# A change to a kernel

A Trainium2 kernel in raw Bass. Each change is traced through the code before it is run; then its result is given, and at the end why.

## The inputs

From the reference program:

~~~python
kernel_name = 'mk_xattn_ffn_d2_seqx_r8_3b5448'
~~~

The reference program's inputs, by name, type and shape:

~~~text
x: float32 [4, 256, 512]
ctx_4096: float32 [4, 1601, 512]
L0_xattn_Wq_d: float32 [512, 64]
L0_xattn_W_qk: float32 [64, 512]
L0_xattn_Wkv_d: float32 [512, 32]
L0_xattn_Wv_u: float32 [32, 512]
L0_ffn_weight_q: int32 [512, 512]
L0_ffn_scale: float32 [512, 4]
L0_ffn_zero_point: float32 [512, 4]
L0_ffn_bias: float32 [512]
L1_xattn_Wq: float32 [1536, 512]
L1_xattn_Wk: float32 [384, 512]
L1_xattn_Wv: float32 [384, 512]
L1_xattn_Wo: float32 [512, 1536]
L1_ffn_W: float32 [512, 512]
L1_ffn_b: float32 [512]
L1_ffn_A: float32 [512, 32]
L1_ffn_Bmat: float32 [32, 512]
L1_ffn_LiMEs: float32 [8, 32]
~~~

## The kernel

This version passes the check below. Parts that the changes do not touch are left out, as marked.

~~~python
from contextlib import ExitStack
import concourse.bass as bass
from concourse import mybir
F32 = mybir.dt.float32
F32R = mybir.dt.float32r
I32 = mybir.dt.int32
ALU = mybir.AluOpType
ACT = mybir.ActivationFunctionType
AX = mybir.AxisListType.X
ds = bass.ds
P = 128
BANK = 512
B, T, D = 4, 256, 512
NC = 1601
DC = D // P
TT = T // P
EPS = 1e-5
H0, HD0, LQ = 16, 32, 64
# ... lines 19 to 22 left out
NG = H0 // G
GC = G * T
QT = GC // P
R, NE = 32, 8
WK = KV1 * HD1
WV = WK + HD0
L1 = T
NK = T + NC
KT0, KT1 = -(-NC // P), -(-NK // P)
# ... lines 32 to 37 left out
class Chain:
    def __init__(self, engine, sem, per, b=0):
        self.engine, self.sem, self.n = engine, sem, 0
        self.base = b * per + ONE if per else 0
    def mark(self, ins):
        self.n += 1
        ins.then_inc(self.sem, 1)
    def link(self, ins):
        self.mark(ins)
        self.engine.wait_ge(self.sem, self.base + self.n)
def norm_stats(dve, chain, x, st, mv, between=lambda: None):
# ... lines 49 to 54 left out
def norm_root(engine, chain, mv, v, t, u, y, pause=lambda: None):
# ... lines 56 to 76 left out
def norm_apply(dve, chain, out, x, mv, y, between=lambda: None):
# ... lines 78 to 84 left out
def layernorm(dve, chain, out, x, st, mv, v, t, u, y, pause=lambda: None, between=lambda: None):
# ... lines 86 to 93 left out
def build(nc, A, out):
# ... lines 95 to 98 left out
    cv_scr = nc.dram_tensor("cv_scr", (B, P, KT0, HD0), F32, kind="Internal").ap()
# ... lines 100 to 103 left out
    with ExitStack() as ctx:
        def sb(name, shape, dt=F32):
            return ctx.enter_context(nc.sbuf_tensor(name, shape, dt))
        ident = sb("ident", [P, P])
        negid = sb("negid", [QT, QT])
        ps = ctx.enter_context(nc.psum_tensor("ps", [P, 8 * BANK], F32))
        ln = {n: sb(f"ln_{n}", s) for n, s in
              (("st", [P, TT, 6]), ("mv", [P, TT, 2]), ("v", [P, TT]), ("t", [P, TT]), ("u", [P, TT]), ("y", [P, TT]))}
        w1T = sb("w1T", [P, DC, D])
        home = [sb(f"home{i}", [P, n], F32R) for i, n in enumerate((NK + 1, 2 * GC, NK + 1))]
        key0 = sb("key0", [HD1 + QT, NK + 1], F32R)
        stored = {n: ctx.enter_context(nc.semaphore(n)) for n in
# ... lines 116 to 132 left out
def context_products(nc, A, ident, negid, ps, ln, home, key0, stored, wkvh, wkvl, wqh, wql, w0T, w1T, bias0, wqd, wvu, wqk, cq, cql, ast0,
                     k_scr, v_scr, cst_scr, cv_scr, wo_scr):
    SIZES = [3 * P, 3 * P, 3 * P, NC - 9 * P]
    TILES = [3, 3, 3, 4]
    NP = len(SIZES)
    N = B * NP
# ... lines 139 to 147 left out
    with ExitStack() as ctx:
        def sb(name, shape, dt=F32):
            return ctx.enter_context(nc.sbuf_tensor(name, shape, dt))
        def sem(name):
            return ctx.enter_context(nc.semaphore(name))
# ... lines 153 to 158 left out
        cn = sb("cn", [P, 2, 4, C0])
# ... lines 160 to 177 left out
        product = sem("group_product")
        w_small, xa_in, xa_done, step_a = sem("w_small_loaded"), sem("xa0_in"), sem("xa0_ready"), sem("dve_step0")
# ... lines 180 to 184 left out
        c_st = [stored[f"c_stored{i}"] for i in range(2)]
        o_st = [sem(f"wo_stored{i}") for i in range(2)]
        block = ctx.enter_context(nc.Block())
        def bank(i, n=BANK):
            return ps[:, i * BANK:i * BANK + n]
# ... lines 190 to 232 left out
        at, count = {}, {"act": 0, "dve": 0}
# ... lines 234 to 242 left out
        def read(g):
            return done[last_reader(g)], at[g][1]
        def rows_in(n, t):
            return min(P, SIZES[n % NP] - t * P)
# ... lines 247 to 255 left out
        def _(sp):
# ... lines 257 to 271 left out
            def load(n):
                b, p = divmod(n, NP)
# ... lines 274 to 276 left out
                sp.dma_start(cnat[:, n % 2, 0:3, :], A["ctx_4096"][b, r0:r0 + 3 * P].rearrange("(a p) d -> p a d", p=P))\
                    .then_inc(ctx_in[n % 2], 16)
                if TILES[p] == 4:
                    if n >= NP:
                        sp.wait_ge(tp, DC * (n - NP + 1))
                    sp.dma_start(ctail[0:rows_in(n, 3), :], A["ctx_4096"][b, r0 + 3 * P:NC])\
# ... lines 283 to 295 stand in the diff
                    sp.dma_start(w0i[:, :, :], A["L0_ffn_weight_q"].rearrange("(a p) i -> p a i", p=P)).then_inc(w_0, 16)
                    sp.dma_start(w0s[:, :, :], A["L0_ffn_scale"].rearrange("(a p) i -> p a i", p=P)).then_inc(w_0, 16)
                    sp.dma_start(w0z[:, :, :], A["L0_ffn_zero_point"].rearrange("(a p) i -> p a i", p=P)).then_inc(w_0, 16)
                elif n == 2:
                    sp.dma_start(wqd[:, :, :], A["L0_xattn_Wq_d"].rearrange("(c p) n -> p c n", p=P)).then_inc(w_small, 16)
                elif n == 6:
                    sp.wait_ge(cs_st, 16 * NP)
                    sp.dma_start(key0[0:HD1, 0:NC].bitcast(F32), cst_scr[0]).then_inc(key_in, 16)
                elif n == 7:
                    sp.wait_ge(w_deq, DC)
                    sp.dma_start(bias0[:, :], A["L0_ffn_bias"].rearrange("(a n) -> a n", a=1).to_broadcast([P, D]))\
                        .then_inc(w_small, 16)
                    sp.wait_ge(*turned(("w", TURNS.rindex("0"))))
                    for half in range(2):
                        for r in range(3):
                            sp.dma_start(wqk_in[half * LQ:(half + 1) * LQ, :, r * HD0:(r + 1) * HD0],
                                         A["L0_xattn_W_qk"].rearrange("l (h e) -> l h e", e=HD0)).then_inc(w_qk, 16)
                elif n == 4:
                    sp.wait_ge(const, 5)
                    for h in range(2):
                        for c in range(2):
                            sp.dma_start(wvu[64 * h:64 * h + HD0, c:2 * NG:2, h, 0:HD0], up[:, h, :, c, :])\
                                .then_inc(w_small, 16)
# ... lines 319 to 325 left out
            for n in range(N):
# ... lines 327 to 330 left out
                for j in range(KB):
                    r0 = L1 + p * 3 * P
                    sp.wait_ge(*read(("k", n, j)))
# ... lines 334 to 337 left out
                if n == 8:
                    sp.wait_ge(wqk_lo, 1)
                    sp.dma_start(xa[:, :, :], A["x"][0].rearrange("(t p) d -> p t d", p=P)).then_inc(xa_in, 16)
                for w in weights_of(n + 1):
                    load_w(w)
                for t in range(TILES[p]):
                    sp.wait_ge(*read(("v", n, t)))
                    for w in weights_of(n)[t:t + 1]:
                        kind, i = turn_of(w)
                        if kind == "o":
                            r, kv = divmod(i, KV1)
                            sp.wait_ge(*read(("w", w)))
# ... lines 350 to 364 left out
        def _(pool):
# ... lines 366 to 381 left out
        def _(pe):
            def open_bank(g):
                n = at[g][0]
                if n >= 4:
                    pe.wait_ge(*read(order[n - 4]))
                return bank_of(g)
            def turn(n):
# ... lines 389 to 391 left out
                pe.wait_ge(ctx_in[s], 16 * sum(1 + (TILES[m % NP] == 4) for m in range(s, n + 1, 2)))
# ... lines 393 to 427 left out
            def values_of(n, t):
# ... lines 429 to 438 left out
                mm.then_inc(product, 1)
            def turn_c(n):
                out = open_bank(("c", n))
                for t in range(TILES[n % NP]):
                    pe.wait_ge(*read(("v", n, t)))
# ... lines 444 to 446 left out
                mm.then_inc(product, 1)
            def turn_x(half):
# ... lines 449 to 454 left out
                mm.then_inc(product, 1)
            def latent_queries():
                out = open_bank(("cq",))
                pe.wait_ge(*read(("x", 1)))
                pe.wait_ge(w_small, 16 * 6)
# ... lines 460 to 463 left out
                mm.then_inc(product, 1)
            def latent_keys(hp):
                out = open_bank(("a", hp))
                if hp == 0:
                    pe.wait_ge(*read(("cq",)))
# ... lines 469 to 471 left out
                mm.then_inc(product, 1)
            def first_max(i):
                out = open_bank(("m", i))
                if i == 0:
                    pe.wait_ge(const, 12)
                    pe.wait_ge(key_in, 16)
                    pe.wait_ge(*read(("a", 1)))
                j, (k0, _, k) = i // KC, cuts[i % KC]
                pe.matmul(out[:, 0:k], ast0[0:HD1, j * P:(j + 1) * P], key0[0:HD1, k0:k0 + k], start=True, stop=True)\
                    .then_inc(product, 1)
            def first_row():
                out = open_bank(("row",))
                pe.wait_ge(mx_done, 1)
                pe.transpose(out[0:QT, 0:P], mx[:, :], ident[:, :]).then_inc(product, 1)
# ... lines 486 to 511 left out
        def _(act):
            act.dma_start(wd[:, :, :], A["L0_xattn_Wkv_d"].rearrange("(c p) n -> p c n", p=P)).then_inc(w_d, 16)
            def piece_hi(n):
                k = SIZES[n % NP]
                if n >= 2:
                    act.wait_ge(*turned(("v", n - 2, TILES[n % NP - 2] - 1)))
                for half in range(2):
                    act.wait_ge(tp, DC * n + 2 * half + 2)
                    src = ps[:, 2 * half * BANK:(2 * half + 2) * BANK].rearrange("p (c m) -> p c m", c=2)
                    act.copy(xh[n % 2][:, 2 * half:2 * half + 2, 0:k], src[:, :, 0:k]).then_inc(xh_done, 1)
            def weight(w):
# ... lines 523 to 527 left out
                if kind == "0":
                    act.copy(w0T[:, :, i * P:(i + 1) * P], src).then_inc(done["act"], 1)
                elif kind == "o":
                    if i >= 2:
                        act.wait_ge(o_st[i % 2], 32 * (i // 2))
                    act.copy(wo_out[:, i % 2, 0, :], bank_of(("w", w))[0:HD1, :]).then_inc(w_hi, 1)
                elif kind == "q":
                    act.copy(wqh[:, :, i * P:(i + 1) * P], src).then_inc(w_hi, 1)
                else:
                    c0 = i * P if kind == "k" else WK + HD0 + i * P
                    act.copy(wkvh[:, :, c0:c0 + P], src).then_inc(w_hi, 1)
            def keys_hi(n, j):
# ... lines 540 to 542 left out
                act.copy(kst[j][:, 0, 0:SIZES[n % NP]], bank_of(("k", n, j))[:, 0:SIZES[n % NP]]).then_inc(k_hi, 1)
            def values_hi(n, t):
                m = rows_in(n, t)
# ... lines 546 to 548 left out
                act.copy(vst[0:m, 0, t, :], bank_of(("v", n, t))[0:m, HD0:WV]).then_inc(v_hi, 1)
            def c_copy(n):
                act.wait_ge(*turned(("c", n)))
# ... lines 552 to 557 stand in the diff
                        weight(g[1])
                        if g[1] == 0:
                            piece_hi(0)
                            act.wait_ge(w_d, 16)
                            act.copy(wkvh[:, :, WK:WK + HD0], wd[:, :, :]).then_inc(wd_hi, 1)
                    elif g[0] == "k":
                        keys_hi(n, g[2])
                        if g[2] == 1 and n + 1 < N:
# ... lines 566 to 573 left out
                    elif g[0] == "cq":
                        act.wait_ge(*turned(g))
                        act.copy(cq[:, :], bank_of(g)[:, 0:T]).then_inc(cq_hi, 1)
                    elif g[0] == "a":
# ... lines 578 to 581 left out
                        act.copy(ast0[0:HD1, g[1] * BANK:(g[1] + 1) * BANK], bank_of(g)[0:HD1, :]).then_inc(a_hi, 1)
                    elif g[0] == "c":
                        c_copy(g[1])
                    if g == ("k", 8, 1):
                        act.wait_ge(w_qk, 16 * 6)
                        act.copy(wqk[:, :, :], wqk_in).then_inc(wqk_hi, 1)
        @block.vector
        def _(dve):
# ... lines 590 to 604 left out
            def weight(w):
# ... lines 606 to 609 left out
                if kind == "1":
                    dve.wait_ge(*turned(("w", w)))
                    dve.tensor_copy(w1T[:, :, i * P:(i + 1) * P], src).then_inc(done["dve"], 1)
                    return
                dve.wait_ge(w_hi, split_weights(w))
                if kind == "o":
                    dve.tensor_tensor(wo_out[:, i % 2, 1, :], bank_of(("w", w))[0:HD1, :], wo_out[:, i % 2, 0, :],
                                      ALU.subtract).then_inc(done["dve"], 1)
                else:
                    c0 = {"k": i * P, "v": WK + HD0 + i * P, "q": i * P}[kind]
                    hi, lo = (wqh, wql) if kind == "q" else (wkvh, wkvl)
                    dve.tensor_tensor(lo[:, :, c0:c0 + P], src, hi[:, :, c0:c0 + P], ALU.subtract).then_inc(done["dve"], 1)
# ... lines 622 to 626 left out
            def values_lo(n, t):
# ... lines 628 to 630 left out
                if t == 0 and n >= 2:
                    dve.wait_ge(c_st[n % 2], c_stored(n - 2))
# ... lines 633 to 640 left out
            def group(n, g):
                if g[0] == "w":
                    weight(g[1])
                    if g[1] == 0:
                        piece_lo(0)
                        dve.wait_ge(wd_hi, 1)
                        dve.tensor_tensor(wkvl[:, :, WK:WK + HD0], wd[:, :, :], wkvh[:, :, WK:WK + HD0],
                                          ALU.subtract).then_inc(wd_lo, 1)
# ... lines 649 to 656 left out
                elif g[0] == "cq":
                    dve.wait_ge(cq_hi, 1)
                    dve.tensor_tensor(cql[:, :], bank_of(g)[0:LQ, 0:T], cq[0:LQ, :], ALU.subtract).then_inc(done["dve"], 1)
                elif g[0] == "a":
                    lo = ast0[2 * HD0:3 * HD0, g[1] * BANK:(g[1] + 1) * BANK]
                    dve.wait_ge(a_hi, g[1] + 1)
                    dve.tensor_tensor(lo, bank_of(g)[2 * HD0:3 * HD0, :], lo, ALU.subtract).then_inc(done["dve"], 1)
# ... lines 664 to 688 left out
def latent_attention_and_ffn(nc, A, ident, negid, ps, ln, home, key0, stored, wkvh, wkvl, wqh, wql, w0T, bias0, wqd, wvu, wqk, cq, cql, ast0,
                             cst_scr, cv_scr, q_scr, k_scr, v_scr, x_scr):
    S = B * NG
    KT = KT0
# ... lines 693 to 702 left out
    OB, M0, RB, SB = 3, 4, 4, 3
    HW = HD0 + 1
    with ExitStack() as ctx:
        def sb(name, shape, dt=F32):
            return ctx.enter_context(nc.sbuf_tensor(name, shape, dt))
        def sem(name):
            return ctx.enter_context(nc.semaphore(name))
        x = sb("x", [P, 2, TT, D])
        xn = sb("xn", [P, TT, D])
# ... lines 712 to 734 left out
        product = sem("ring_product")
# ... lines 736 to 741 left out
        def bank(i, n=BANK):
            return ps[:, i * BANK:i * BANK + n]
# ... lines 744 to 752 left out
        def beside(s):
            b, g = divmod(s, NG)
            e, f = b - 1, b + 1
            extra, tail = {LEAD + 2: [("raise", s - 1)]} if s else {5 * i + 4: [("a", 0, 4 + i)] for i in range(4)}, []
            if g == 0 and e >= 0:
                extra |= {20: [("xt", e, 0, 0)], 21: [("xt", e, 0, 1)], 23: [("a", b, 4)], 25: [("a", b, 5)],
                          27: [("a", b, 6)], 29: [("a", b, 7)]}
                tail = [("ffn", e, 0), ("ffn", e, 1)]
            if g == 1 and e >= 0:
                extra |= {18: [("xt", e, 1, 0)], 19: [("xt", e, 1, 1)], 23: [("q", e, 0)], 28: [("q", e, 1)]}
                tail = [("q", e, 2)]
            if g == 2 and e >= 0:
                extra |= {12: [("q", e, 3)], 17: [("q", e, 4)]}
                tail = [("q", e, 5)] if e < B - 2 else []
            if g == 2 and f < B:
                extra |= {20: [("xat", f, 0)], 21: [("xat", f, 1)], 24: [("cq", f)], 27: [("a", f, 0)], 30: [("a", f, 1)]}
            if g == 3 and 0 <= e < B - 2:
                extra |= {21: [("q", e, 6)], 27: [("q", e, 7)]}
                tail = [("q", e, 8), ("q", e, 9)]
            if g == 3 and f < B:
                extra |= {12: [("a", f, 2)], 16: [("a", f, 3)]}
            main, ahead = [], maxima(s + 2, 0, LEAD)
            for i in range(LEAD if s else 0, NI):
                main += extra.get(i, []) + maxima(s + 1, i, i + 1)
            return main, [("row", s + 1)] + ahead[:LEAD // 2], tail + ahead[LEAD // 2:]
# ... lines 778 to 814 left out
        at, order, count = {}, [], {"act": 0, "dve": 0}
# ... lines 816 to 823 left out
        def read(g):
            return (row_read, g[1]) if g[0] == "row" else (done[last_reader(g)], at[g][1])
# ... lines 826 to 830 left out
        def _(sp):
# ... lines 832 to 889 left out
        def _(pool):
# ... lines 891 to 919 left out
        def _(pe):
# ... lines 921 to 974 left out
            def ring_item(g):
# ... lines 976 to 978 left out
                if g[0] == "max":
                    _, s, i = g
                    (b, grp), (j, ch) = divmod(s, NG), divmod(i, len(cuts))
                    k0, _, k = cuts[ch] if s < S else next_cuts[ch]
# ... lines 983 to 1048 left out
        def _(act):
# ... lines 1050 to 1063 left out
            def ring_item(g):
                if g[0] not in ("xat", "cq", "a", "xt", "q") or g[0] == "xt" and g[2:] == (0, 1):
                    return
                src = bank_of(g)
                act.wait_ge(*turned(g))
                if g[0] == "xat":
                    act.copy(xaT[:, 2 * g[2]:2 * g[2] + 2, :], src.rearrange("p (c m) -> p c m", c=2)).then_inc(done["act"], 1)
                elif g[0] == "cq":
                    act.copy(cq[:, :], src[:, 0:T]).then_inc(cq_hi, 1)
                elif g[0] == "a":
                    act.copy(ast[g[2] // 4][0:HD1, g[2] % 4 * BANK:(g[2] % 4 + 1) * BANK], src[0:HD1, :]).then_inc(ahi, 1)
                elif g[0] == "xt":
                    dst = (xth if g[2] else xT)[:, 2 * g[3]:2 * g[3] + 2, :]
                    act.copy(dst, src.rearrange("p (c m) -> p c m", c=2)).then_inc(xth_done if g[2] else done["act"], 1)
                else:
                    _, e, u = g
                    if qkv_free(e, u):
                        act.wait_ge(q_st[u % 2], qkv_free(e, u))
                    act.copy(qst[:, u % 2, 0, 0:width(u)].bitcast(F32R), src[:, 0:width(u)]).then_inc(qhi, 1)
# ... lines 1083 to 1094 left out
        def _(dve):
            wait_context_stored(dve)
            chain_a, chain = Chain(dve, step_a, 0), Chain(dve, step_f, 0)
# ... lines 1098 to 1107 left out
            def end_norm():
                _, n, x_rows, out, chain_of, ready = waiting.pop()
# ... lines 1110 to 1120 left out
            def attended(s, src):
# ... lines 1122 to 1133 left out
                dve.wait_ge(*read(("raise", s)))
                dve.wait_ge(step_f, chain.n)
# ... lines 1136 to 1139 left out
                dve.wait_ge(step_f, chain.n)
            def ring_item(g):
# ... lines 1142 to 1144 left out
                if g[0] == "max":
                    _, s, i = g
# ... lines 1147 to 1152 left out
                    if i == NI - 1:
                        dve.wait_ge(*read(g))
# ... lines 1155 to 1170 left out
                elif g[0] == "cq":
                    dve.wait_ge(cq_hi, g[1])
                    dve.tensor_tensor(cql[:, :], src[0:LQ, 0:T], cq[0:LQ, :], ALU.subtract).then_inc(done["dve"], 1)
                elif g[0] == "a":
                    lo = ast[g[2] // 4][2 * HD0:3 * HD0, g[2] % 4 * BANK:(g[2] % 4 + 1) * BANK]
                    dve.wait_ge(ahi, 8 * g[1] + g[2] - 3)
                    dve.tensor_tensor(lo, src[2 * HD0:3 * HD0, :], lo, ALU.subtract).then_inc(done["dve"], 1)
                elif g[0] == "xt":
# ... lines 1179 to 1182 left out
                    else:
                        dve.wait_ge(xth_done, 2 * g[1] + g[3] + 1)
                        dve.tensor_tensor(xtl[:, cols, :], src.rearrange("p (c m) -> p c m", c=2), xth[:, cols, :],
                                          ALU.subtract).then_inc(done["dve"], 1)
                elif g[0] == "ffn":
                    _, e, t = g
                    xs = x[:, e % 2, t, :]
                    dve.wait_ge(*turned(g))
                    dve.tensor_tensor(xs, src, xs, ALU.add).then_inc(done["dve"], 1)
                    dve.wait_ge(*read(g))
# ... lines 1193 to 1195 left out
                else:
                    _, e, u = g
# ... lines 1198 to 1201 left out
            for g in to_read:
                ring_item(g)
# ... lines 1204 to 1207 left out
def grouped_attention(nc, A, ident, negid, ps, ln, home, key0, stored, q_scr, k_scr, v_scr, x_scr, wo_scr, sum_scr, o_scr, w1T, out):
    S = B * KV1
    KT = KT1
    keys = [P] * (KT - 1) + [NK - (KT - 1) * P]
    cuts = widths(NK, 4)
    NI = QT * len(cuts)
# ... lines 1214 to 1219 stand in the diff
    OWN = ("invert", "normal", "low")
    with ExitStack() as ctx:
        def sb(name, shape, dt=F32):
            return ctx.enter_context(nc.sbuf_tensor(name, shape, dt))
        def sem(name):
            return ctx.enter_context(nc.semaphore(name))
# ... lines 1226 to 1240 left out
        pf = sb("pf", [P, 2, BANK])
        xTs = sb("xT1", [P, 2, DC, T])
        x = sb("x1", [P, B, TT, D])
        xn = sb("xn1", [P, TT, D])
        o = sb("o1", [P, GC])
        oh = sb("o1h", [HD1, GC], F32R)
        ol = sb("o1l", [HD1, GC], F32R)
# ... lines 1248 to 1262 stand in the diff
        sc = sb("sc", [2, 4])
        dg = sb("dg", [2, 2])
        scl = sb("scl", [P, 2])
        lg = sb("lg", [P, B, NE])
        pb = sb("pb", [P, B, NE])
        top = sb("top", [P, B, NE])
        wt = sb("wt", [P, B, NE])
        r4 = sb("r4", [P, B])
        wT = sb("wT", [NE, B * P])
        sums = sb("sums", [QT, P])
        w_small, const = sem("w_small1"), sem("const1")
# ... lines 1274 to 1279 left out
        on_done, osh_done, osl_done = sem("o_normal"), sem("o_stacked_hi"), sem("o_stacked_lo")
        ring_mm, ring_done, mxr_done = sem("ring_product"), sem("ring_read"), sem("max_ready1")
        row_mm, row_done = sem("max_turned1"), sem("max_row1")
# ... lines 1283 to 1290 stand in the diff
        OB, M0, RB, SB = 3, 5, 3, 3
        def bank(i, n=BANK):
            return ps[:, i * BANK:i * BANK + n]
# ... lines 1294 to 1296 left out
        def beside(s):
            maxima = [("max", s + 1, i) for i in range(NI)] if s + 1 < S else []
            if s == 0:
                return [None] * 12 + maxima
            if s == S:
                return [("h", *LATE[0]), ("sum", s - 1, 0)] + [("out", s - 1, i) for i in range(TT * G)]
            e = (s - 1) // KV1 - 1 if s % KV1 == 1 else -1
            later = [("turn", e, 0), ("turn", e, 1), ("h", e, 0), ("h", e, 1), ("z", e, 0), ("h8", e, 0), ("dl", e, 0)] \
                if e >= 0 else [None] * 7
            later = [None if item and item[0] == "h" and item[1:] in LATE else item for item in later]
            most = maxima or [None] * NI
            own = [(kind, s - 1, 0) for kind in ("invert", "normal", "low")]
            order = most[:11] + own[:1] + most[11:13] + later[:2] + most[13:17] + [None] + most[17:19] + own[1:2] + [None] + \
                later[2:3] + most[19:22] + [None] + most[22:24] + later[3:4] + most[24:26] + later[4:6] + most[26:28] + \
                later[6:] + [None, None] + own[2:]
            for i in range(NO):
                order += [("stacked", s - 1, i)] + most[28 + 2 * i:30 + 2 * i]
# ... lines 1314 to 1320 stand in the diff
        for s in range(S + 1):
            for item in beside(s) + (last_batch() if s == S else []):
                if item and item[0] not in OWN:
                    ring[item] = len(ring)
        def xT_of(e):
            return xTs[:, e % 2, :, :] if e < B - 1 else orec[:, :].rearrange("p (c m) -> p c m", c=DC)
        def read(kind, a, i):
            return ring_done, ring[kind, a, i] + 1
# ... lines 1329 to 1331 left out
        def _(sp):
# ... lines 1333 to 1360 left out
                sp.dma_start(x[:, b, :, :].rearrange("p a d -> p (a d)"), x_scr[b]).then_inc(x_in, 16)
            wait_latents_stored(sp)
            load_v(0, 0, FIRST, v0_in)
# ... lines 1364 to 1377 stand in the diff
            load_q(1, 1)
            load_values(1)
            load_k(2, 0)
# ... lines 1381 to 1384 left out
            for s in range(S):
                if 0 < s < S - 1:
# ... lines 1387 to 1398 left out
            for n in range(B * TT):
                b, t = divmod(n, TT)
# ... lines 1401 to 1404 left out
        def _(pool):
            wait_latents_stored(pool)
            ready = Chain(pool, const, 0)
            ready.link(pool.memset(vh[:, :, :, HD1:HD1 + 1].bitcast(F32), 1.0))
# ... lines 1409 to 1415 stand in the diff
                    cols = slice(half * BANK, (half + 1) * BANK)
# ... lines 1417 to 1422 stand in the diff
                n = ring[kind, a, i]
                at = bank(M0 + n % RB)
                if n >= RB:
                    pe.wait_ge(ring_done, n - RB + 1)
                if kind == "max":
# ... lines 1428 to 1433 left out
                    k0, _, k = cuts[ch]
# ... lines 1435 to 1460 left out
                elif kind == "turn":
                    if i == 0:
                        pe.wait_ge(n_done, a + 1)
                    for c in range(2):
                        for t in range(TT):
                            mm = pe.transpose(at[:, c * T + t * P:c * T + (t + 1) * P],
                                              xn[:, t, (2 * i + c) * P:(2 * i + c + 1) * P], ident[:, :])
                elif kind == "h":
                    if i == 0:
                        pe.wait_ge(*read("turn", a, 1))
                    for c in range(DC):
# ... lines 1472 to 1486 stand in the diff
                pe.transpose(bank(M0)[0:QT, 0:P], mx[:, :], ident[:, :]).then_inc(row_mm, 1)
            def scores(s, kt, fill):
                n = s * KT + kt
# ... lines 1490 to 1505 left out
            def values(s, kt, fill):
# ... lines 1507 to 1515 left out
                for half in range(2):
                    out, cols = bank(OB + half)[0:HD1 + 1, :], slice(half * BANK, (half + 1) * BANK)
# ... lines 1518 to 1520 left out
                    pe.wait_ge(plo, 2 * n + half + 1)
                    mm = pe.matmul(out, vh[0:m, s % 2, kt, :], pl[0:m, n % 2, cols], start=False, stop=(kt == KT - 1))
                    if half == 0:
                        fill()
# ... lines 1525 to 1531 stand in the diff
                    if item and item[0] not in OWN:
                        ring_item(*item)
                if s == 0:
                    scores(0, 0, lambda: None)
                for kt in range(KT):
# ... lines 1537 to 1539 left out
                    elif s + 1 < S:
                        scores(s + 1, 0, lambda: None)
                    if s + 1 < S and kt == KT - 2:
                        max_rows(s + 1)
                    late = kt > KT - 4
                    values(s, kt, (lambda: None) if late else fill)
# ... lines 1546 to 1581 stand in the diff
            wait_latents_stored(act)
            def probs(s, kt):
                n = s * KT + kt
                if n >= 2:
                    act.wait_ge(av_mm, n - 1)
                for half in range(2):
                    src = bank((2 * n + half) % SB)[0:keys[kt], :]
                    cols = slice(half * BANK, (half + 1) * BANK)
                    act.wait_ge(s_mm, 2 * n + half + 1)
                    act.activation(ph[0:keys[kt], n % 2, cols], src, ACT.Exp, scale=S1).then_inc(phi, 1)
                    if 2 * n + half >= 2:
                        act.wait_ge(plo, 2 * n + half - 1)
                    act.activation(pf[0:keys[kt], half, :], src, ACT.Exp, scale=S1).then_inc(exp_done, 1)
# ... lines 1595 to 1600 left out
            def spread_parts(s):
                act.wait_ge(rec_out, 16 * (s + 1))
                act.dma_start(orec[0:HD1, :], sum_scr.to_broadcast([HD1, GC])).then_inc(rec_in, 16)
# ... lines 1604 to 1611 left out
            def stacked_hi(s):
# ... lines 1613 to 1615 left out
                act.copy(osh[:, :, :], os[:, :, :]).then_inc(osh_done, 1)
            probs(0, 0)
            for s in range(S):
# ... lines 1619 to 1625 left out
                if s + 1 < S:
                    probs(s + 1, 0)
                act.wait_ge(av_mm, (s + 1) * KT)
                if s:
                    act.wait_ge(o_out, 16 * s)
                for half in range(2):
# ... lines 1632 to 1641 stand in the diff
                dve.wait_ge(*read("max", s, NI - 1))
                if s > 1:
                    dve.wait_ge(row_mm, s - 1)
                dve.reduce_max(mx[:, :], pm[:, :, :], AX).then_inc(mxr_done, 1)
            def rows_of(s):
                dve.wait_ge(row_mm, s)
                shift_rows(dve, qh[s % 3][HD1:HD1 + QT, :], bank(M0)[0:QT, 0:P], negid).then_inc(row_done, 1)
            def ring_item(kind, a, i):
                n = ring[kind, a, i]
                at = bank(M0 + n % RB)
                if kind == "max" and i == 0 and a > 1:
                    dve.wait_ge(mxr_done, a - 1)
                if kind == "out":
                    dve.wait_ge(*(read("out", a, i - TT) if i >= TT else read("sum", a, 0)))
                if kind == "stacked":
                    if a % KV1:
                        dve.wait_ge(*read("stacked", a - 1, i))
                    elif i == 0:
                        dve.wait_ge(x_in, 16 * (a // KV1 + 1))
                dve.wait_ge(ring_mm, n + 1)
                if kind == "max":
                    j, ch = i // len(cuts), i % len(cuts)
                    ins = dve.reduce_max(pm[:, j, ch:ch + 1], at[:, 0:cuts[ch][1]], AX)
                elif kind == "sum":
                    ins = dve.reciprocal(rec[:, :], at[:, 0:QT])
                elif kind == "out":
                    xs = x[:, a // KV1, i % TT, :]
                    ins = dve.scalar_tensor_tensor(xs, at, rec[:, i:i + 1], xs, ALU.mult, ALU.add)
                elif kind == "stacked":
                    xs = x[:, a // KV1, i // (D // OW), i % (D // OW) * OW:(i % (D // OW) + 1) * OW]
                    ins = dve.tensor_tensor(xs, at[:, 0:OW], xs, ALU.add)
                elif kind == "turn":
                    ins = dve.tensor_copy(xT_of(a)[:, 2 * i:2 * i + 2, :], at.rearrange("p (c m) -> p c m", c=2))
# ... lines 1675 to 1681 stand in the diff
                    ins = dve.tensor_copy(dlall[:, a, :], at[:, 0:NE])
                ins.then_inc(ring_done, 1)
            chain = Chain(dve, step, 0)
            def normalise(e, pause):
                dve.wait_ge(*(read("stacked", KV1 * e + KV1 - 1, NO - 1) if e < B - 1 else read("out", S - 1, TT * G - 1)))
                layernorm(dve, chain, xn, x[:, e, :, :], ln["st"], ln["mv"], ln["v"], ln["t"], ln["u"],
                          ln["y"], pause, pause).then_inc(n_done, 1)
# ... lines 1689 to 1691 left out
            def normal_o(s):
                dve.wait_ge(rec_in, 16 * (s + 1))
                dve.tensor_tensor(o[0:HD1, :], o[0:HD1, :], orec[0:HD1, :], ALU.mult).then_inc(on_done, 1)
            def stacked_lo(s):
                dve.wait_ge(osh_done, s + 1)
                dve.tensor_tensor(osl[:, :, :], os[:, :, :], osh[:, :, :].bitcast(F32), ALU.subtract).then_inc(osl_done, 1)
            wait_latents_stored(dve)
# ... lines 1699 to 1707 stand in the diff
                    for _ in range(n):
                        item = next(items, None)
                        if item and item[0] in OWN:
                            {"invert": invert, "normal": normal_o, "low": stacked_lo}[item[0]](s - 1)
                        elif item:
                            ring_item(*item)
                if s % KV1 == 1 and s > 1:
                    normalise((s - 1) // KV1 - 1, lambda: fill(1))
                for kt in range(KT):
                    late = kt > KT - 4
                    if kt + 1 < KT:
                        fill(2)
                    if not late:
                        fill(2)
                    if s + 1 < S and kt == KT - 3:
                        max_all(s + 1)
                        rows_of(s + 1)
            dve.wait_ge(oh_done, 1)
            dve.tensor_tensor(ol[:, :], o[0:HD1, :], oh[:, :].bitcast(F32), ALU.subtract).then_inc(ol_done, 1)
# ... lines 1727 to 1732 stand in the diff
            flat = "p b e -> p (b e)"
            dve.wait_ge(ring_done, len(ring))
            for i, rows in enumerate((h8all, dlall)):
                sf = rows[:, :, :].rearrange(flat)
                link(dve.scalar_tensor_tensor(ab[:, i, :], sf, -1.0, sf, ALU.mult, ALU.max))
            dve.reduce_max(pmx[:, :], ab[:, :, :], AX).then_inc(to_pe, 1)
            dve.wait_ge(from_pe, 1)
            link(dve.reduce_max(sc[:, 0:1], bank(2)[0:2, 0:P], AX))
            link(dve.tensor_scalar(sc[:, 1:2], sc[:, 0:1], 1e-6, None, ALU.max))
# ... lines 1742 to 1748 stand in the diff
                return a.rearrange("p (b o) -> p b o", o=1).broadcast_to([P, B, NE])
            link(dve.reduce_max(r4[:, :], lg[:, :, :], AX))
            dve.tensor_tensor(lg[:, :, :], lg[:, :, :], over(r4[:, :]), ALU.subtract).then_inc(to_exp, 1)
# ... lines 1752 to 1754 left out
            link(dve.tensor_tensor(pb[:, :, :], pb[:, :, :], over(r4[:, :]), ALU.mult))
            for b in range(B):
                link(dve.max(top[:, b, :], pb[:, b, :]))
            dve.tensor_tensor(lg[:, :, :], pb[:, :, :], top[:, :, 1:2].broadcast_to([P, B, NE]), ALU.subtract)\
                .then_inc(to_exp, 1)
            dve.wait_ge(from_exp, 2)
            link(dve.tensor_scalar(wt[:, :, :], wt[:, :, :], 1.0, None, ALU.add))
            link(dve.reciprocal(wt[:, :, :], wt[:, :, :]))
            link(dve.tensor_tensor(wt[:, :, :], wt[:, :, :], pb[:, :, :], ALU.mult))
            link(dve.reduce_sum(r4[:, :], wt[:, :, :], AX))
# ... lines 1765 to 1778 stand in the diff
                dve.tensor_tensor(x[:, b, t, :], delta_bank(n), x[:, b, t, :], ALU.add).then_inc(y_done, 1)
_INS = ["x", "ctx_4096", "L0_xattn_Wq_d", "L0_xattn_W_qk", "L0_xattn_Wkv_d", "L0_xattn_Wv_u", "L0_ffn_weight_q",
        "L0_ffn_scale", "L0_ffn_zero_point", "L0_ffn_bias", "L1_xattn_Wq", "L1_xattn_Wk", "L1_xattn_Wv",
        "L1_xattn_Wo", "L1_ffn_W", "L1_ffn_b", "L1_ffn_A", "L1_ffn_Bmat", "L1_ffn_LiMEs"]
# ... lines 1783 to 1797 left out
~~~

## The check

Each version is built for the chip and then run in the instruction-level simulator with its race detector on. The run must end, and the outputs must be finite and agree with the reference within bounds. A version can fail by a data race, a semaphore race, a deadlock, NaN or inf, wrong values, a read of memory that it has not written, or a refusal by the build. The simulator fills memory that was never written with NaN and refuses most reads of bytes that still belong to an earlier tile.

## Change 1, to the kernel above

~~~diff
--- before.py
+++ after.py
@@ -283,13 +283,15 @@
                         .then_inc(ctx_in[n % 2], 16)
             def store_c(n):
                 b, p = divmod(n, NP)
+                if TILES[p] == 4:
+                    m = rows_in(n, 3)
+                    sp.wait_ge(*read(("v", n, 3)))
+                    sp.dma_start(cv_scr[b, 0:m, KT0 - 1, :], cn[0:m, n % 2, 3, 0:HD0]).then_inc(c_st[n % 2], 16)
                 sp.wait_ge(*read(("c", n)))
                 sp.dma_start(cst_scr[b, :, p * 3 * P:p * 3 * P + SIZES[p]], cs[:, 0:SIZES[p]].bitcast(F32))\
                     .then_inc(cs_st, 16)
-                sp.dma_start(cv_scr[b, :, 3 * p:3 * p + 3, :], cn[:, n % 2, 0:3, 0:HD0]).then_inc(c_st[n % 2], 16)
-                if TILES[p] == 4:
-                    m = rows_in(n, 3)
-                    sp.dma_start(cv_scr[b, 0:m, KT0 - 1, :], cn[0:m, n % 2, 3, 0:HD0]).then_inc(c_st[n % 2], 16)
+                if n < N - 1:
+                    sp.dma_start(cv_scr[b, :, 3 * p:3 * p + 3, :], cn[:, n % 2, 0:3, 0:HD0]).then_inc(c_st[n % 2], 16)
             up = A["L0_xattn_Wv_u"].rearrange("l (g h c e) -> l h g c e", g=NG, h=2, c=2)
             def load_small(n):
                 if n == 1:
@@ -552,6 +554,9 @@
                 if n:
                     act.wait_ge(cs_st, 16 * n)
                 act.copy(cs[:, 0:SIZES[n % NP]], bank_of(("c", n))[0:C0, 0:SIZES[n % NP]]).then_inc(c_hi, 1)
+                if n == N - 1:
+                    b, p = divmod(n, NP)
+                    act.dma_start(cv_scr[b, :, 3 * p:3 * p + 3, :], cn[:, n % 2, 0:3, 0:HD0]).then_inc(c_st[n % 2], 16)
             for n in range(N + 1):
                 for g in groups(n):
                     if g[0] == "w":
@@ -1214,6 +1219,8 @@
     FIRST = 4
     OC = G * HD1 // P
     OW = D
+    KZ = 3
+    ZB = KZ * R
     NU = H1 * HD1 // T + -(-WK // T) + TT
     NO = TT * D // OW
     LATE = [(B - 2, 0), (B - 2, 1), (1, 1)]
@@ -1248,15 +1255,17 @@
         rec = sb("rec1", [P, G * TT])
         pm = sb("pm1", [P, QT, len(cuts)])
         mx = sb("mx1", [P, QT])
-        aw = sb("aw", [P, DC, R])
+        aw = sb("aw", [P, DC, KZ * R])
         liT = sb("liT", [R, NE])
         bias8 = sb("bias8", [P, NE])
-        z = sb("z", [R, B, T])
+        z = sb("z", [ZB, B, T])
         h8all = sb("h8all", [P, B, NE])
         dlall = sb("dlall", [P, B, NE])
-        zp = sb("zp", [R + 1, B, T])
-        li = sb("li", [NE, R])
-        bm = sb("bm", [R + 1, D])
+        zp = sb("zp", [ZB + 2, B, T], F32R)
+        li = sb("li", [NE, KZ, R])
+        bm = sb("bm", [ZB + 2, D])
+        bmr = sb("bm_parts", [ZB + 2, D], F32R)
+        sign = sb("part_sign", [ZB + 2, 1])
         ones2 = sb("ones2", [2, P])
         ab = sb("ab", [P, 2, B * NE])
         pmx = sb("pmx", [P, 2])
@@ -1283,8 +1292,10 @@
         s_mm, phi, exp_done, plo = sem("scores1"), sem("probs_hi"), sem("probs1"), sem("probs_lo")
         av_mm, o_done, n_done = sem("values1"), sem("o_copied1"), sem("x_normal")
         oh_done, ol_done = sem("o_hi"), sem("o_lo")
+        late_mm, last_mm, last_xT = sem("late_products"), sem("last_turned"), [sem("last_xT0"), sem("last_xT1")]
         step, w_mix, mix_ones = sem("dve_step1"), sem("w_mixture"), sem("mixture_ones")
         to_exp, from_exp, to_pe, from_pe = sem("exp_asked"), sem("exp_given"), sem("pe_asked"), sem("pe_given")
+        scale_out, zp_hi, zp_step = sem("scale_copied"), sem("zp_hi"), sem("zp_step")
         bm_done, zp_done, d_mm, y_done, o_st = sem("bm_scaled"), sem("zp_ready"), sem("delta_product"), sem("y_ready"), \
             sem("out_stored")
         block = ctx.enter_context(nc.Block())
@@ -1314,7 +1325,7 @@
             return order
         def last_batch():
             e = B - 1
-            return [("h", *late) for late in LATE[1:]] + [("turn", e, 0), ("turn", e, 1), ("z", e, 0), ("h8", e, 0), ("dl", e, 0)]
+            return [("z", e, 0), ("h8", e, 0), ("dl", e, 0)]
         def delta_bank(n):
             return bank(4 + n % 4 if n < (B - 1) * TT else n % TT)
         ring = {}
@@ -1364,14 +1375,16 @@
             load_values(0)
             load_k(1, 0)
             load_q(1, 0)
-            sp.dma_start(aw[:, :, :], A["L1_ffn_A"].rearrange("(c p) r -> p c r", p=P)).then_inc(w_small, 16)
+            for k in range(KZ):
+                sp.dma_start(aw[:, :, k * R:(k + 1) * R], A["L1_ffn_A"].rearrange("(c p) r -> p c r", p=P)).then_inc(w_small, 16)
             with nc.allow_non_contiguous_dma(reason="256 values"):
                 sp.dma_start(liT[:, :], A["L1_ffn_LiMEs"].rearrange("e r -> r e")).then_inc(w_small, 16)
             sp.dma_start(bias8[:, :], A["L1_ffn_b"][0:NE].rearrange("(a n) -> a n", a=1).to_broadcast([P, NE]))\
                 .then_inc(w_small, 16)
-            sp.dma_start(bm[0:R, :], A["L1_ffn_Bmat"]).then_inc(w_mix, 16)
-            sp.dma_start(bm[R:R + 1, :], A["L1_ffn_b"].rearrange("(a n) -> a n", a=1)).then_inc(w_mix, 16)
-            sp.dma_start(li[:, :], A["L1_ffn_LiMEs"]).then_inc(w_mix, 16)
+            for k in range(KZ):
+                sp.dma_start(bm[k * R:(k + 1) * R, :], A["L1_ffn_Bmat"]).then_inc(w_mix, 16)
+                sp.dma_start(li[:, k, :], A["L1_ffn_LiMEs"]).then_inc(w_mix, 16)
+            sp.dma_start(bm[ZB:ZB + 2, :], A["L1_ffn_b"].rearrange("(a n) -> a n", a=1).to_broadcast([2, D])).then_inc(w_mix, 16)
             load_wo(0)
             load_x(0)
             load_k(1, 1)
@@ -1409,7 +1422,7 @@
             ready.link(pool.memset(vl[:, :, :, HD1:HD1 + 1].bitcast(F32), 0.0))
             ones_ready = Chain(pool, mix_ones, 0)
             ones_ready.link(pool.memset(ones2[:, :], 1.0))
-            ones_ready.link(pool.memset(zp[R:R + 1, :, :], 1.0))
+            ones_ready.link(pool.memset(zp[ZB:ZB + 2, :, :].bitcast(F32), 1.0))
             for n in range(S * KT):
                 m = keys[n % KT]
                 for half in range(2):
@@ -1417,6 +1430,16 @@
                     pool.wait_ge(exp_done, 2 * n + half + 1)
                     pool.tensor_tensor(pl[0:m, n % 2, cols], pf[0:m, half, :], ph[0:m, n % 2, cols].bitcast(F32),
                                        ALU.subtract).then_inc(plo, 1)
+            exact = Chain(pool, zp_step, 0)
+            pool.wait_ge(plo, 2 * S * KT)
+            pool.wait_ge(scale_out, 1)
+            for b in range(B):
+                product = pf[R:2 * R, 1, b % 2 * T:(b % 2 + 1) * T]
+                scale = pf[R:2 * R, 0, b * P:(b + 1) * P].rearrange("r (a o) -> r a o", o=1).broadcast_to([R, P, 2])
+                exact.link(pool.tensor_tensor(product.rearrange("r (a n) -> r a n", n=2),
+                                              z[R:2 * R, b, :].rearrange("r (a n) -> r a n", n=2), scale, ALU.mult))
+                pool.wait_ge(zp_hi, b + 1)
+                pool.tensor_tensor(zp[R:2 * R, b, :], product, zp[R:2 * R, b, :].bitcast(F32), ALU.subtract).then_inc(zp_done, 1)
         @block.tensor
         def _(pe):
             def ring_item(kind, a, i):
@@ -1472,15 +1495,16 @@
                         mm = pe.matmul(at, xT_of(a)[:, c, i * P:(i + 1) * P], w1T[:, c, :], start=(c == 0), stop=(c == DC - 1))
                 elif kind == "z":
                     if a == B - 1:
-                        pe.wait_ge(*read("turn", a, 1))
+                        for half in range(2):
+                            pe.wait_ge(last_xT[half], 1)
                     for c in range(DC):
-                        mm = pe.matmul(at[0:R, 0:T], aw[:, c, :], xT_of(a)[:, c, :], start=(c == 0), stop=(c == DC - 1))
+                        mm = pe.matmul(at[0:ZB, 0:T], aw[:, c, :], xT_of(a)[:, c, :], start=(c == 0), stop=(c == DC - 1))
                 elif kind == "h8":
                     for c in range(DC):
                         mm = pe.matmul(at[:, 0:NE], xT_of(a)[:, c, 1:T:2], w1T[:, c, 0:NE], start=(c == 0), stop=(c == DC - 1))
                 else:
                     pe.wait_ge(*read("z", a, 0))
-                    mm = pe.matmul(at[:, 0:NE], z[:, a, 1:T:2], liT[:, :], start=True, stop=True)
+                    mm = pe.matmul(at[:, 0:NE], z[0:R, a, 1:T:2], liT[:, :], start=True, stop=True)
                 mm.then_inc(ring_mm, 1)
             def max_rows(s):
                 pe.wait_ge(mxr_done, s)
@@ -1525,7 +1549,7 @@
                 mm.then_inc(av_mm, 1)
             for s in range(S):
                 if s == 1:
-                    pe.wait_ge(w_small, 48)
+                    pe.wait_ge(w_small, 16 * (KZ + 2))
                 items = iter(beside(s))
                 def fill():
                     item = next(items, None)
@@ -1546,36 +1570,53 @@
                     if not late:
                         fill()
                 assert next(items, None) is None
-            for item in beside(S) + last_batch():
+            for item in beside(S):
                 ring_item(*item)
             pe.wait_ge(exp_done, 2 * S * KT)
             pe.wait_ge(o_done, 2 * S)
+            for n, (late_e, late_t) in enumerate(LATE[1:]):
+                for c in range(DC):
+                    mm = pe.matmul(bank(OB + n), xT_of(late_e)[:, c, late_t * P:(late_t + 1) * P], w1T[:, c, :],
+                                   start=(c == 0), stop=(c == DC - 1))
+                mm.then_inc(late_mm, 1)
+            pe.wait_ge(n_done, B)
+            for half in range(2):
+                for c in range(2):
+                    for t in range(TT):
+                        mm = pe.transpose(bank(half)[:, c * T + t * P:c * T + (t + 1) * P],
+                                          xn[:, t, (2 * half + c) * P:(2 * half + c + 1) * P], ident[:, :])
+                mm.then_inc(last_mm, 1)
+            for item in last_batch():
+                ring_item(*item)
+            own_steps = iter([(t, c) for t in range(TT) for c in range(DC)])
+            def own(steps):
+                for _ in range(steps):
+                    t, c = next(own_steps)
+                    pe.matmul(bank(t), xT_of(B - 1)[:, c, t * P:(t + 1) * P], w1T[:, c, :], start=(c == 0), stop=False)
+            own(1)
             pe.wait_ge(mix_ones, 2)
             pe.wait_ge(to_pe, 1)
             pe.matmul(bank(2)[0:2, 0:P], pmx[:, :], ident[:, :], start=True, stop=True).then_inc(from_pe, 1)
+            own(1)
             pe.wait_ge(to_pe, 2)
-            pe.matmul(bank(3)[:, 0:2], ones2[:, :], dg[:, :], start=True, stop=True).then_inc(from_pe, 1)
-            def own(t, c0, c1):
-                for c in range(c0, c1):
-                    pe.matmul(bank(t), xT_of(B - 1)[:, c, t * P:(t + 1) * P], w1T[:, c, :], start=(c == 0), stop=False)
-            own(0, 0, DC)
+            pe.matmul(bank(5)[:, 0:2], ones2[:, :], dg[:, :], start=True, stop=True).then_inc(from_pe, 1)
+            own(5)
             pe.wait_ge(to_pe, 3)
             for b in range(B):
                 mm = pe.matmul(bank(2)[0:NE, b * P:(b + 1) * P], wt[:, b, :], ident[:, :], start=True, stop=True)
             mm.then_inc(from_pe, 1)
-            own(1, 0, DC // 2)
+            own(1)
             pe.wait_ge(to_pe, 4)
-            pe.wait_ge(w_mix, 48)
-            pe.matmul(bank(3)[0:R, :], li[:, :], wT[:, :], start=True, stop=True).then_inc(from_pe, 1)
-            own(1, DC // 2, DC)
-            pe.wait_ge(bm_done, 1)
+            pe.wait_ge(w_mix, 16 * (2 * KZ + 1))
+            pe.matmul(bank(2)[0:ZB, :], li[:, :, :].rearrange("e k r -> e (k r)"), wT[:, :], start=True, stop=True).then_inc(from_pe, 1)
+            pe.wait_ge(bm_done, 2)
             for n in range(B * TT):
                 b, t = divmod(n, TT)
                 if t == 0:
                     pe.wait_ge(zp_done, b + 1)
                 if 4 <= n < (B - 1) * TT:
                     pe.wait_ge(y_done, n - 3)
-                pe.matmul(delta_bank(n), zp[:, b, t * P:(t + 1) * P], bm[:, :], start=(b < B - 1), stop=True)\
+                pe.matmul(delta_bank(n), zp[:, b, t * P:(t + 1) * P], bmr[:, :], start=(b < B - 1), stop=True)\
                     .then_inc(d_mm, 1)
         @block.scalar
         def _(act):
@@ -1632,10 +1673,15 @@
                     act.copy(o[0:HD1 + 1, half * BANK:(half + 1) * BANK], bank(OB + half)[0:HD1 + 1, :]).then_inc(o_done, 1)
                 send_sums(s)
             act.copy(oh[:, :], o[0:HD1, :]).then_inc(oh_done, 1)
+            act.wait_ge(last_mm, 1)
+            act.copy(xT_of(B - 1)[:, 0:2, :], bank(0).rearrange("p (c m) -> p c m", c=2)).then_inc(last_xT[0], 1)
             act.wait_ge(to_exp, 1)
             act.activation(pb[:, :, :], lg[:, :, :], ACT.Exp).then_inc(from_exp, 1)
             act.wait_ge(to_exp, 2)
             act.activation(wt[:, :, :], lg[:, :, :], ACT.Exp, scale=-2.0).then_inc(from_exp, 1)
+            act.wait_ge(plo, 2 * S * KT)
+            act.wait_ge(from_pe, 4)
+            act.copy(pf[0:ZB, 0, :], bank(2)[0:ZB, :]).then_inc(scale_out, 1)
         @block.vector
         def _(dve):
             def max_all(s):
@@ -1675,7 +1721,7 @@
                 elif kind == "h":
                     ins = dve.tensor_tensor(x[:, a, i, :], at, x[:, a, i, :], ALU.add)
                 elif kind == "z":
-                    ins = dve.tensor_copy(z[:, a, :], at[0:R, 0:T])
+                    ins = dve.tensor_copy(z[:, a, :], at[0:ZB, 0:T])
                 elif kind == "h8":
                     ins = dve.tensor_tensor(h8all[:, a, :], at[:, 0:NE], bias8[:, :], ALU.add)
                 else:
@@ -1699,9 +1745,16 @@
             for i in (1, 2):
                 dve.memset(kh[i][HD1:HD1 + QT, :].bitcast(F32), 1.0).then_inc(ones, 1)
                 dve.memset(kh[i][0:HD1, NK:NK + 1].bitcast(F32), 0.0).then_inc(ones, 1)
-            dve.wait_ge(w_small, 48)
-            dve.wait_ge(w_mix, 48)
-            dve.tensor_scalar(bm[0:R, :], bm[0:R, :], 16.0 / R, None, ALU.mult).then_inc(bm_done, 1)
+            dve.wait_ge(w_small, 16 * (KZ + 2))
+            dve.wait_ge(w_mix, 16 * (2 * KZ + 1))
+            lows, bias = slice(2 * R, ZB), slice(ZB, ZB + 2)
+            chain.link(dve.tensor_scalar(bm[0:ZB, :], bm[0:ZB, :], 16.0 / R, None, ALU.mult))
+            chain.link(dve.tensor_copy(bmr[:, :], bm[:, :]))
+            dve.tensor_tensor(bmr[lows, :], bm[lows, :], bmr[lows, :].bitcast(F32), ALU.subtract).then_inc(bm_done, 1)
+            chain.link(dve.tensor_scalar(sign[bias, :], ident[bias, ZB + 1:ZB + 2], -2.0, 1.0, ALU.mult, ALU.add))
+            chain.link(dve.tensor_scalar(bm[bias, :], bm[bias, :], ident[bias, ZB + 1:ZB + 2], None, ALU.mult))
+            dve.scalar_tensor_tensor(bmr[bias, :], bmr[bias, :].bitcast(F32), sign[bias, :], bm[bias, :], ALU.mult, ALU.add)\
+                .then_inc(bm_done, 1)
             for s in range(S):
                 items = iter(beside(s))
                 def fill(n):
@@ -1727,6 +1780,8 @@
             for item in beside(S):
                 ring_item(*item)
             normalise(B - 1, lambda: None)
+            dve.wait_ge(last_mm, 2)
+            dve.tensor_copy(xT_of(B - 1)[:, 2:4, :], bank(1).rearrange("p (c m) -> p c m", c=2)).then_inc(last_xT[1], 1)
             for item in last_batch():
                 ring_item(*item)
             link = chain.link
@@ -1742,7 +1797,7 @@
             link(dve.reciprocal(sc[:, 2:3], sc[:, 1:2]))
             dve.tensor_scalar(dg[:, :], ident[0:2, 0:2], sc[:, 2:3], 0.5, ALU.mult, ALU.mult).then_inc(to_pe, 1)
             dve.wait_ge(from_pe, 2)
-            link(dve.tensor_copy(scl[:, :], bank(3)[:, 0:2]))
+            link(dve.tensor_copy(scl[:, :], bank(5)[:, 0:2]))
             link(dve.tensor_scalar(pb[:, :, :], dlall[:, :, :], scl[:, 1:2], None, ALU.mult))
             link(dve.scalar_tensor_tensor(lg[:, :, :], h8all[:, :, :], scl[:, 0:1], pb[:, :, :], ALU.mult, ALU.add))
             def over(a):
@@ -1765,14 +1820,20 @@
             link(dve.tensor_scalar(r4[:, :], r4[:, :], 1e-9, None, ALU.add))
             link(dve.reciprocal(r4[:, :], r4[:, :]))
             dve.tensor_tensor(wt[:, :, :], wt[:, :, :], over(r4[:, :]), ALU.mult).then_inc(to_pe, 1)
+            def add_late(n):
+                e, t = LATE[1 + n]
+                dve.wait_ge(late_mm, n + 1)
+                link(dve.tensor_tensor(x[:, e, t, :], bank(OB + n), x[:, e, t, :], ALU.add))
+            add_late(0)
             dve.wait_ge(from_pe, 3)
             dve.tensor_copy(wT[:, :], bank(2)[0:NE, :]).then_inc(to_pe, 1)
-            dve.wait_ge(from_pe, 4)
+            add_late(1)
+            dve.wait_ge(scale_out, 1)
             for b in range(B):
-                dve.tensor_tensor(zp[0:R, b, :].rearrange("r (a n) -> r a n", n=2),
+                dve.tensor_tensor(zp[0:ZB, b, :].rearrange("r (a n) -> r a n", n=2),
                                   z[:, b, :].rearrange("r (a n) -> r a n", n=2),
-                                  bank(3)[0:R, b * P:(b + 1) * P].rearrange("r (a o) -> r a o", o=1).broadcast_to([R, P, 2]),
-                                  ALU.mult).then_inc(zp_done, 1)
+                                  pf[0:ZB, 0, b * P:(b + 1) * P].rearrange("r (a o) -> r a o", o=1).broadcast_to([ZB, P, 2]),
+                                  ALU.mult).then_inc(zp_hi, 1)
             for n in range(B * TT):
                 b, t = divmod(n, TT)
                 dve.wait_ge(d_mm, n + 1)
~~~

### Trace

**Step 1, the hunks.**
- `store_c`: the tail store of `cn` moves ahead, behind `read(("v", n, 3))`. The 3-tile store on SP is skipped at n=15.
- `c_copy`: ACT issues that store at n=15, on `c_st[1]`.
- Constants `KZ=3`, `ZB=96`.
- Tiles: `aw` [128,4,96], `z` [96,..], `zp` [98,..] F32R, `li` [8,3,32], `bm` [98,512], new `bmr` F32R and `sign`.
- New semaphores `late_mm`, `last_mm`, `last_xT`, `scale_out`, `zp_hi`, `zp_step`.
- `last_batch` loses the two late `h` items and both `turn` items.
- SP loads: `w_small` 5 DMAs, `w_mix` 7.
- Pool: memset of rows 96:98, and a final loop making the low parts.
- PE: z/dl shapes, the w_small wait, late products in banks 3 and 4, last transposes in banks 0 and 1, `own` split up, the scale product in bank 2, `scl` in bank 5.
- ACT: copies half of xT(3) and the scale into `pf`.
- DVE: z copy, `bmr` preparation, the other xT half, `add_late`, the zp loop.

**Step 2, stores of cn.** Is `cn` complete when the tail is stored? `turn_c` starts after `read(("v", n, t))` for each t, so the v read is the readiness mark its consumer also uses. The SP store at n=3 uses `read(("v", 3, 3))`. The DVE lines that write cn are left out. At n=15 ACT waits `turned(("c", 15))`. PE issued that turn only after the v reads for t=0..3, so tiles 0..2 are ordered before ACT's DMA.

**Step 3, c_st counts.** n=15 still gives 32 on `c_st[1]`, now from two queues. The printed wait is `c_stored(n - 2)` at t=0; for n=15 it concerns n=13. Both n=15 stores follow the v groups of 15, which follow that wait, so no n=15 increment can fill it. The total is unchanged. The body of the end wait is left out.

**Step 4, load counts.** `w_small`: 3 of aw, liT, bias8 = 80; waits are 16*5 = 80. `w_mix`: 3*(bm+li)+1 = 7, so 112; waits are 16*7 = 112. All 98 rows of bm are loaded: 0..95 by k, and 96..97 by the broadcast. No wait is printed between these loads.

**Step 5, bmr arithmetic.** Rows 0..95 are scaled and linked. The copy rounds all 98 rows into bmr and is linked. Rows 64..95 become B − hi(B), and bm_done reaches 1. For the bias, `ident[96,97]`=0 and `ident[97,97]`=1, so sign is +1 and −1, and bm becomes 0 and b. Then bmr row 96 = hi(b)·1+0 and row 97 = −hi(b)+b. Each consumer follows a link, which closes the same-engine read-after-write that the Trainium skill (VectorE, DRAIN) warns about. In each op with more than one SBUF input, the inputs all start at partition 96 or all at 64, so no op has SBUF inputs from different quadrants. PE waits `bm_done` 2, which matches two increments.

**Step 6, does the three-part sum give the product?** zp rows 0..31 hold zh, rows 32..63 hold zl, and rows 64..95 hold zh. bmr holds Bh, Bh, Bl. The sum is zh·Bh + zl·Bh + zh·Bl, and two rows of ones add hi(b)+lo(b). Only zl·Bl is missing, which is negligible. z has three equal copies because aw is triplicated. `dl` takes `z[0:R]`, as before with K=32.

**Step 7, ring change.** `ring` is built from the same functions that the engines walk, and only its end shrinks. Does anyone read a removed key? z at a=3 used `read("turn", a, 1)`; that is replaced by `last_xT[0]` and `[1]`. `h` reads "turn" only for items still in the ring; `normalise(3)` reads "out". Nothing looks for ("turn",3,·).

**Step 8, late products.** `LATE[1:]` is (2,1),(1,1). xT(2) is in slot 0 and xT(1) in slot 1, while xT(3) is `orec`, so neither slot is overwritten. `("h",2,0)` in beside(S) has waited for turn (2,1). Banks 3 and 4 held the value sums; `o_done` 2S closes that. DVE reads them in `add_late(0)` and `(1)` on late_mm 1 and 2. Bank 4 is reused by `delta_bank(0)`. PE first waits `zp_done` 1, which follows zp_hi 1, issued after the linked add_late(1). Ordered.

**Step 9, last transposes.** Banks 0 and 1 held scores; `exp_done` 2·S·KT is waited. `n_done` B covers xn, with one increment per normalise. ACT reads bank 0 at last_mm 1 while PE fills bank 1: different banks, so no collision. DVE reads bank 1 at last_mm 2. Can orec still be in use when ACT writes? The last `normal_o` precedes `normalise(3)` on DVE, and the layernorm's links and n_done carry that order through PE to ACT. z waits for both copies before reading and before `own` writes bank 0.

Is there a cycle? ACT makes `oh` before waiting last_mm. DVE needs oh for ol and the out items, PE's out items need ol, then n_done 4, then the transposes. DVE waits last_mm 2 only after normalise. It terminates.

**Step 10, own.** 1+1+5+1 = 8 = TT·DC. The order is (0,0); (0,1); (0,2),(0,3),(1,0),(1,1),(1,2); (1,3). Each bank opens once with start=True, and between these steps only banks 2 and 5 are written. Delta n=6,7 go to banks 0,1 with start=False onto set bits.

**Step 11, banks 2 and 5.** Bank 5 is a ring bank. DVE waited `ring_done, len(ring)` before to_pe 2, so it is free. The scl copy is linked before to_pe 3, and delta n=1 comes later. Bank 2: pmx rows are read before to_pe 2, the wt rows before to_pe 4, and the scale product is 96×512 fp32, exactly one bank. ACT reads it at from_pe 4; nothing writes it afterwards.

**Step 12, pf as scratch.** ACT overwrites half 0 after `plo` 2·S·KT, when every Pool read has finished. Pool waits the same count, then `scale_out`. GpSimd gets only SBUF operands, all on partitions 32..63. For b=0, product goes to columns 0..255 and is linked, zp_hi 1 is waited, zp[32:64,0] becomes product − hi, and zp_done is 1. b=2 rewrites columns 0..255. Can b=0's subtract still be reading them? No: b=1's linked product, issued after that subtract, has already completed. Closed.

PE gets zp[:,b] through zp_done, which implies zp_hi. Rows 96:98 come through mix_ones 2, written as `.bitcast(F32)`, the way vh's ones are.

**Step 13, space and legality.** Growth is about 1024 (aw) + 256 (li) + 2048 (bmr) + the small sign tile. The whole total cannot be formed from the printed lines. The F32R outputs on DVE and Pool are typed as such; the delta operands are both F32R with K=98 and N=512.

**Step 14, weighing.** No fault was found. The riskiest access is ACT's write of xT(3) into orec, closed by `pe.wait_ge(n_done, B)` ahead of last_mm. Next is the reuse of the pf product slot. A residual risk lies in unseen space and the hidden cn lines. The forecast is a pass.

Verdict before the run: it passes the check (chance of passing: 80 in 100).

### Result

The version passed the check. It also gave the right result on a Trainium2 chip.

## Why change 1 passed

A near version failed with a data race:

~~~text
PsumBankConflict: PSUM bank conflict (core 0): Activation READ(ps) and the earlier DVE READ(ps) both use PSUM bank 2, partitions 32-63, and nothing orders them: the earlier instruction is DVE instruction #1853 and engine Activation is only synchronized with DVE instructions through #1848.
Prior Instruction I-22364 : DVE TensorTensor out=[dt.float32r@zp_set+768:[[1024, 96], [1, 256]]] in=[dt.float32@z_set+768:[[1024, 96], [1, 256]], dt.float32@ps_set+1408:[[4096, 96], [1, 128], [0, 2]]] op=AluOpType.mult  update:S[zp_hi]++1
[cut]
~~~

From that version to this one:

~~~diff
--- before.py
+++ after.py
@@ -1682,5 +1682,5 @@
             act.wait_ge(plo, 2 * S * KT)
             act.wait_ge(from_pe, 4)
-            act.copy(pf[R:2 * R, 0, :], bank(2)[R:2 * R, :]).then_inc(scale_out, 1)
+            act.copy(pf[0:ZB, 0, :], bank(2)[0:ZB, :]).then_inc(scale_out, 1)
         @block.vector
         def _(dve):
@@ -1829,9 +1829,9 @@
             dve.tensor_copy(wT[:, :], bank(2)[0:NE, :]).then_inc(to_pe, 1)
             add_late(1)
-            dve.wait_ge(from_pe, 4)
+            dve.wait_ge(scale_out, 1)
             for b in range(B):
                 dve.tensor_tensor(zp[0:ZB, b, :].rearrange("r (a n) -> r a n", n=2),
                                   z[:, b, :].rearrange("r (a n) -> r a n", n=2),
-                                  bank(2)[0:ZB, b * P:(b + 1) * P].rearrange("r (a o) -> r a o", o=1).broadcast_to([ZB, P, 2]),
+                                  pf[0:ZB, 0, b * P:(b + 1) * P].rearrange("r (a o) -> r a o", o=1).broadcast_to([ZB, P, 2]),
                                   ALU.mult).then_inc(zp_hi, 1)
             for n in range(B * TT):
~~~

The tight spot is PSUM bank 2 after the scale product. In the near version `act.copy(pf[R:2 * R, 0, :], bank(2)[R:2 * R, :])` and DVE's zp loop, reading `bank(2)[0:ZB, ...]`, both started at `from_pe` 4. Neither waited for the other. The message names that pair: Activation READ against DVE READ with `update:S[zp_hi]++1`, bank 2, partitions 32-63.

The rule is in the message and in the Trainium skill (PSUM): two engines on one bank and quadrant collide, reads against reads included.

Here ACT alone reads the product, through `act.copy(pf[0:ZB, 0, :], bank(2)[0:ZB, :])`. DVE waits `dve.wait_ge(scale_out, 1)` and reads `pf[0:ZB, 0, ...]` in SBUF. The wider copy is needed because DVE now takes all 96 rows from `pf`; the wait orders its read after ACT's write. DVE's remaining bank 2 reads after the ring are the `reduce_max` into `sc`, which is linked before `to_pe` 2, and the `wT` copy. The `wT` copy increments `to_pe`, which PE waits for at 4 before the product that gives `from_pe` 4, so both precede ACT's copy. Later deltas use banks 4 to 7, then 0 and 1.

Pool needs the same copy and waits for `scale_out` too, then reads only SBUF.

The trace in hindsight. The forecast was right. 

Step 11 came nearest to the decisive place, but closed bank 2 with "nothing writes it afterwards". That is true and not enough, since a second reader also conflicts. Step 12 used `scale_out` only for Pool; DVE's wait on it and its reading of `pf` instead of the bank were not traced. The real risk was thus only partly closed.

The result settles the residual doubt on space and on the hidden `cn` lines, on which steps 2, 3 and 13 partly rested. Recounts agree: `w_small` 80, `w_mix` 112, eight `own` steps, and `delta_bank(0)` is bank 4.

To carry over. When a change gives a PSUM result to a second engine, list every reader of that bank and quadrant as well as every writer. Check that a wait orders each pair of engines, or that only one engine reads the bank and the others take its SBUF copy after its semaphore.
